# A change to a kernel

A Trainium2 kernel in Tile for eight cores. Each change is traced through the code before it is run; then its result is given, and at the end why.

## The inputs

From the reference program:

~~~python
kernel_name = 'mk_adaln_d1_jaxref_r4_645181'
~~~

The reference program's inputs, by name, type and shape, before any split over the cores:

~~~text
L0_attn_x: bfloat16 [16, 512, 256]
L0_attn_W_in: bfloat16 [512, 256]
L0_attn_W_state: bfloat16 [128, 256]
L0_attn_W_dt: bfloat16 [128, 256]
L0_attn_b_dt: bfloat16 [128]
L0_attn_A_log: bfloat16 [128]
L0_attn_W_C: bfloat16 [256, 128]
L0_attn_D: bfloat16 [256]
L0_attn_W_out: bfloat16 [256, 256]
L0_ffn_W_r: bfloat16 [256, 256]
L0_ffn_W_k: bfloat16 [256, 256]
L0_ffn_W_v: bfloat16 [256, 256]
L0_ffn_mu_r: bfloat16 [256]
L0_ffn_mu_k: bfloat16 [256]
L0_c: bfloat16 [16, 256]
L0_wmod: bfloat16 [256, 1536]
~~~

## The kernel

This version passes the check below. Lines that stand in the diff are not repeated here, as marked.

~~~python
import math
from concourse import bass, mybir
from concourse.libnrt import PhysicalAddress, get_dma_mask_from_physical, logical_to_physical_core_id
from concourse.masks import make_identity
BF = mybir.dt.bfloat16
F32 = mybir.dt.float32
ACT = mybir.ActivationFunctionType
ALU = mybir.AluOpType
ENG = mybir.EngineType
# ... lines 10 to 133 stand in the diff
    return n / 1.2 + (51.0 if psum else 93.0) + 93.0 * ptr
def pe(n, m=1):
    return m * max(n * 0.52, 27.0)
def kernel(tc, ins, outs):
    nc = tc.nc
    V, S, G, T = nc.vector, nc.scalar, nc.gpsimd, nc.tensor
    x = ins["L0_attn_x"]
    out = outs[0]
    P = Plan()
    op = P.op
    with (
        tc.sbuf_pool(name="w", bufs=1) as wp,
        tc.psum_pool(name="ps", bufs=1) as pp,
        tc.manual_schedule(),
    ):
        def wt(name, shape, dt=BF):
            return wp.tile(shape, dt, name=name)
        banks = {c: [pp.tile([128, 1024] if c == "pt" else [128, 512], BF if c == "pt" else F32, name=f"{c}{i}") for i in range(n)] for c, n in PSUM_BANKS.items()}
        xq = [wt(f"x{q}", [128, 2, 256]) for q in range(4)]
        w_in = wt("w_in", [128, 4, 256])
        w_sd = wt("w_sd", [128, 2, 256])
        w_c = wt("w_c", [128, 2, 128])
        w_o = wt("w_o", [128, 2, 256])
        w_r = wt("w_r", [128, 2, 256])
        w_k = wt("w_k", [128, 2, 256])
        w_v = wt("w_v", [128, 2, 256])
        wmod = wt("wmod", [128, 2, 1536])
        cT = wt("cT", [128, 2, 2])
        small = wt("small", [128, 8])
        def rows(name):
            return ins[name][:, :].rearrange("(k p) d -> p k d", p=128)
        def load_x(q):
            v = x[q // 2, 256 * (q % 2):256 * (q % 2) + 256, :]
# ... lines 167 to 174 stand in the diff
        load_x(1)
        nc.sync.dma_start(out=w_in[:, 2:4], in_=rows("L0_attn_W_in")[:, 2:4])
        nc.sync.dma_start(out=w_sd[:, 0, :], in_=ins["L0_attn_W_state"][:, :])
        nc.sync.dma_start(out=w_sd[:, 1, :], in_=ins["L0_attn_W_dt"][:, :])
        nc.sync.dma_start(out=w_in[:, 0:2], in_=rows("L0_attn_W_in")[:, 0:2])
        load_x(2)
        load_x(3)
        nc.sync.dma_start(out=w_o[:], in_=rows("L0_attn_W_out"))
        load_mod(2, 6)
        nc.sync.dma_start(out=w_c[:], in_=rows("L0_attn_W_C"))
# ... lines 185 to 191 stand in the diff
        G.memset(mhalf[:], -0.5)
        zero = wt("zero", [128, 1], F32)
        G.memset(zero[:], 0.0)
        h2T = [wt(f"h2T{b}", [128, 2, 514]) for b in range(2)]
        for b in range(2):
            G.memset(h2T[b][:, :, 0:2], 0.0)
        for i, n in enumerate(["L0_attn_b_dt", "L0_attn_A_log"]):
            G.dma_start(out=small[:, i:i + 1], in_=ins[n][:].rearrange("(p o) -> p o", o=1))
        for i, n in enumerate(["L0_attn_D", "L0_ffn_mu_r", "L0_ffn_mu_k"]):
            G.dma_start(out=small[:, 2 + 2 * i:4 + 2 * i], in_=ins[n][:].rearrange("(k p) -> p k", p=128))
# ... lines 202 to 211 stand in the diff
        tv = th_c[:].rearrange("p (k b) -> p k b", k=2)
        o_tanh = op({"act": (97., lambda: S.activation(out=th_c[:], in_=cTf, func=ACT.Tanh, scale=0.5))}, w=["thc"], at=AT["c"])
        op({"dve": (73., lambda: V.scalar_tensor_tensor(out=th_c[:], in0=th_c[:], scalar=1.0, in1=cTf, op0=ALU.add, op1=ALU.mult))}, r=["thc"], w=["thc"])
        for i in range(3):
            op({"dve": (71., lambda i=i: V.tensor_copy(sc[:, :, i, :], tv))}, r=["thc"], w=[f"sc{i}"])
            if i < 2:
                op({"dve": (73., lambda i=i: V.tensor_tensor(out=tv, in0=tv, in1=sc[:, :, i, :], op=ALU.subtract))}, r=[f"sc{i}"], w=["thc"])
# ... lines 219 to 225 stand in the diff
                for s in range(n):
                    for ko in range(2):
                        c0 = m0 * 256 + s * 128
                        T.matmul(ps.t[:, 6 * s:6 * s + 6], wmod[:, ko, c0:c0 + 128], sc[:, ko].rearrange("p i b -> p (i b)"), start=ko == 0, stop=ko == 1)
            op({"pe": (pe(6, 2 * n), mm)}, r=SC, w=[name + "p"], bank=[ps], at=at)
            op({"dve": (dve(6 * n), lambda: V.tensor_scalar(out=t3[:].rearrange("p s i b -> p (s i b)"), in0=ps.f(6 * n), scalar1=0.5, scalar2=None, op0=ALU.mult)),
                "act": (act(6 * n), lambda: S.mul(t3[:].rearrange("p s i b -> p (s i b)"), ps.f(6 * n), 0.5))}, r=[name + "p"], w=[name + "3"], bank=[ps])
            def add(e, a, b, o):
                return lambda: e.tensor_tensor(out=o, in0=a, in1=b, op=ALU.add)
            op({"dve": (80., add(V, t3[:, :, 2, :], t3[:, :, 1, :], r[:]))}, r=[name + "3"], w=[name])
            op({"dve": (80., add(V, r[:], t3[:, :, 0, :], r[:]))}, r=[name, name + "3"], w=[name])
            op({"dve": (71., lambda: V.tensor_scalar(out=r[:, plus:plus + 2, :], in0=r[:, plus:plus + 2, :], scalar1=1.0, scalar2=None, op0=ALU.add))}, r=[name], w=[name])
            return r
        def gate(v, key, name):
            a = wt(name, [128, 2, 2], F32)
            t = wt(name + "t", [128, 2, 2], F32)
            op({"pool": (185., lambda: G.tensor_scalar(out=t[:], in0=v, scalar1=0.0, scalar2=0.5, op0=ALU.is_ge, op1=ALU.subtract)),
                "dve": (72., lambda: V.tensor_scalar(out=t[:], in0=v, scalar1=0.0, scalar2=0.5, op0=ALU.is_ge, op1=ALU.subtract))}, r=[key], w=[name + "t"])
            op({"pool": (150., lambda: G.tensor_tensor(out=a[:], in0=t[:], in1=v, op=ALU.mult)),
                "dve": (72., lambda: V.tensor_tensor(out=a[:], in0=t[:], in1=v, op=ALU.mult))}, r=[key, name + "t"], w=[name])
            op({"pool": (185., lambda: G.tensor_scalar(out=a[:], in0=a[:], scalar1=0.125, scalar2=4.0, op0=ALU.max, op1=ALU.mult)),
                "dve": (72., lambda: V.tensor_scalar(out=a[:], in0=a[:], scalar1=0.125, scalar2=4.0, op0=ALU.max, op1=ALU.mult))}, r=[name], w=[name])
            op({"pool": (150., lambda: G.tensor_tensor(out=a[:], in0=t[:], in1=a[:], op=ALU.mult)),
                "dve": (72., lambda: V.tensor_tensor(out=a[:], in0=t[:], in1=a[:], op=ALU.mult))}, r=[name, name + "t"], w=[name])
            return a
        def norm(src, key, n, name, prio, at=0.0, bf=False):
# ... lines 252 to 258 stand in the diff
            for j in range(n):
                op({"dve": (75., lambda j=j: V.bn_aggr(out=mv[:, j, :], in_=st[:, j, :]))}, r=[f"{name}s{j}"], w=[f"{name}m{j}"], prio=prio)
            ms = [f"{name}m{j}" for j in range(n)]
            def pw():
# ... lines 263 to 291 stand in the diff
                        T.transpose(p.t[:, ci * 256 + r * 128:ci * 256 + (r + 1) * 128], src[:, k0 + r, ci * 128:(ci + 1) * 128], ident[:])
            op({"pe": (pe(128, 4), f)}, w=[name], bank=[p], at=at)
            return p
        moda = mod_cols(0, 2, "moda", AT["mod0"], 2)
        hT = [wt(f"hT{b}", [128, 2, 512]) for b in range(2)]
        hs = [wt(f"hs{b}", [128, 512]) for b in range(2)]
        sg = [wt(f"sg{b}", [128, 2, 512]) for b in range(2)]
        wgT = wt("wgT", [128, 2, 256])
        wsT = wt("wsT", [128, 2, 256])
# ... lines 301 to 314 stand in the diff
                    T.matmul(wbp.t[:, do * 256:(do + 1) * 256], w_in[:, eo, do * 128:(do + 1) * 128], wsT[:, eo, :], start=eo == 0, stop=eo == 1)
            op({"pe": (pe(256, 2), f)}, r=["wsT"], w=[f"wbp{do}"], bank=[wbp], at=AT["wu"])
            op(copyout(wbd[:, do, :], lambda do=do: wbp.t[:, do * 256:(do + 1) * 256], 256), r=[f"wbp{do}"], w=[f"wbd{do}"], bank=[wbp])
        for q in range(4):
            b, t0 = q // 2, 256 * (q % 2)
# ... lines 320 to 340 stand in the diff
        L = []
        op({"dve": (70., lambda: V.tensor_copy(scal[:, 0:2], small[:, 0:2]))}, w=["scal"], at=AT["alog"])
        op({"dve": (72., lambda: V.scalar_tensor_tensor(out=sp[:, 1:2], in0=scal[:, 1:2], scalar=-1.0, in1=scal[:, 1:2], op0=ALU.mult, op1=ALU.min))}, r=["scal"], w=["sp1"])
        op({"dve": (72., lambda: V.tensor_scalar(out=sp[:, 0:1], in0=scal[:, 1:2], scalar1=0.0, scalar2=1e-4, op0=ALU.max, op1=ALU.add))}, r=["scal"], w=["sp0"])
        L.append(op({"act": (95., lambda: S.activation(out=sp[:, 2:3], in_=sp[:, 1:2], func=ACT.Exp))}, r=["sp1"], w=["sp2"], after=[o_set6]))
        L.append(op({"act": (95., lambda: S.activation(out=sp[:, 3:4], in_=sp[:, 2:3], func=ACT.Ln, bias=1.0))}, r=["sp2"], w=["sp3"], after=[o_set6]))
# ... lines 347 to 380 stand in the diff
        op({"pe": (pe(128, 2), f)}, w=["wcp"], bank=[wcp], at=AT["wc"])
        op(copyout(wcT[:], lambda: wcp.t[:, 0:256], 256, True), r=["wcp"], w=["wcT"], bank=[wcp])
        def scaled(src, g, key, name, at):
            dg = wt(name, [128, 2, 2, 128])
            for r in range(2):
# ... lines 386 to 395 stand in the diff
                        T.matmul(pv[:, :, r, :], src[:, r, ci * 128:(ci + 1) * 128], dg[:, r], start=True, stop=True)
                op({"pe": (pe(256, 2), f)}, r=[f"{name}{r}{b}" for r in range(2) for b in range(2)], w=[f"{name}p{ci}"], bank=[ps], at=at)
                res.append(ps)
            return res
        wog = wt("wog", [128, 2, 2, 256])
        wod = wt("wod", [128, 2, 2, 256])
        for ci, ps in enumerate(scaled(w_o, ga, "ga", "dgo", AT["wo"])):
            op(scaleout(wod[:, ci].rearrange("p b e -> p (b e)"), lambda ps=ps: ps.f(), 512, scal[:, 2 + ci:3 + ci]), r=[f"dgop{ci}", "scal2"], w=[f"wod{ci}"], bank=[ps])
            op(copyout(wog[:, ci].rearrange("p b e -> p (b e)"), lambda ps=ps: ps.f(), 512), r=[f"dgop{ci}"], w=[f"wog{ci}"], bank=[ps])
        ab = {}
        for nm_, src, o in (("k", w_k, 2), ("r", w_r, 0)):
            p = wtrans(src, f"w{nm_}p", AT["w" + nm_])
            a_, b_ = wt("wA" + nm_, [128, 2, 256]), wt("wB" + nm_, [128, 2, 256])
            for ci in range(2):
                i = lambda p=p, ci=ci: p.t[:, ci * 256:(ci + 1) * 256]
                op(scaleout(a_[:, ci, :], i, 256, scal[:, 4 + o + ci:5 + o + ci], True), r=[f"w{nm_}p", "scal2"], w=[f"A{nm_}{ci}"], bank=[p])
                op(scaleout(b_[:, ci, :], i, 256, omu[:, o + ci:o + ci + 1], True), r=[f"w{nm_}p", "omu"], w=[f"B{nm_}{ci}"], bank=[p])
            ab[nm_] = (a_, b_)
        wvg = wt("wvg", [128, 2, 2, 256])
        for ci, ps in enumerate(scaled(w_v, gb, "gb", "dgv", AT["wv"])):
            op(scaleout(wvg[:, ci].rearrange("p b e -> p (b e)"), lambda ps=ps: ps.f(), 512, 0.5, ptr=0), r=[f"dgvp{ci}"], w=[f"wvg{ci}"], bank=[ps])
        gath = [wt(f"gath{k}", [128, 8, n, 256]) for k, (b, t0, n) in enumerate(CHUNKS)]
        mine = [wt(f"mine{k}", [128, n, 256]) for k, (b, t0, n) in enumerate(CHUNKS)]
        def send(k):
            b, t0, n = CHUNKS[k]
            ov = out[b::2, t0:t0 + n * 128, :].rearrange("r (j p) d -> j p r d", p=128)
            for arm in tc.SwitchCoreId([ENG.Pool, ENG.SP], n=512):
                rank = arm.logical % 8
                base = arm.logical - rank
                node = arm.node_id_4
                ph = [logical_to_physical_core_id(base + r, node, trn_type="TRN2") for r in range(8)]
                tgt = PhysicalAddress.from_phys(ph[0], node_id=node)
                mask = [get_dma_mask_from_physical(ph[r], ph[0]) if r else 0 for r in range(8)]
                if rank == 0:
                    cc.wait_entry_barrier(synchronizes=[gath[k][:]])
                    cc.wait_inc(cc.sems[k], sum(bin(m).count("1") for m in mask), acquire=[gath[k][:]])
                    for j in range(n):
                        nc.sync.dma_start(out=ov[j, :, 0], in_=mine[k][:, j])
                        nc.sync.dma_start(out=ov[j, :, 1:8], in_=gath[k][:, 1:8, j])
                else:
                    cc.remote_dma(gath[k][:, rank], mine[k][:], remote_sem=cc.sems[k], pid=tgt.pnc, routing_id=tgt.rid, dma_engine_mask=mask[rank])
        last_send = None
        for k, (b, t0, n) in enumerate(CHUNKS):
# ... lines 439 to 445 stand in the diff
            ka = wt(f"ka{k}", [128, 2, N])
            th = wt(f"th{k}", [128, n * 256], F32)
            rv = wt(f"rv{k}", [128, n * 256], F32)
            def f(k=k, b=b, t0=t0, n=n, po=po):
# ... lines 450 to 462 stand in the diff
                        T.matmul(po.t[:, j * 256:(j + 1) * 256], zT[:, do, j * 128:(j + 1) * 128], wog[:, do, b, :], start=False, stop=j == n - 1 and do == 1)
            op({"pe": (pe(256, 2 * n), f)}, r=[f"z{k}", f"D{k}", "wog0", "wog1"], w=[f"o{k}"], bank=[po], prio=pr_)
            op({"dve": (dve(256 * n), lambda n=n, po=po, x1=x1, xv=xv: V.tensor_tensor(out=x1[:], in0=po.f(n * 256).rearrange("p (j e) -> p j e", j=n), in1=xv, op=ALU.add))}, r=[f"o{k}"], w=[f"x1{k}"], bank=[po], prio=pr_)
            xh = norm(x1, f"x1{k}", n, f"b{k}", pr_)
# ... lines 467 to 473 stand in the diff
                def f(h=h, t0=t0, N=N, pk=pk, H=H):
                    A, B = ab["k"]
                    o = pk.t[:, h * N:(h + 1) * N]
                    for ci in range(2):
                        T.matmul(o, A[:, ci, h * 128:(h + 1) * 128], H[:, ci, 2 + t0:2 + t0 + N], start=ci == 0, stop=False)
# ... lines 479 to 485 stand in the diff
                    o = pr.t[:, j * 256:(j + 1) * 256]
                    s0 = t0 + j * 128
                    for ci in range(2):
                        T.matmul(o, H[:, ci, 2 + s0:2 + s0 + 128], A[:, ci, :], start=ci == 0, stop=False)
                        T.matmul(o, H[:, ci, 1 + s0:1 + s0 + 128], B[:, ci, :], start=False, stop=ci == 1)
                op({"pe": (pe(256, 4), f)}, r=hk + ["Ar0", "Ar1", "Br0", "Br1"], w=[f"r{k}{j}"], bank=[pr], prio=pr_)
            op({"act": (act(n * 256), lambda n=n, pr=pr, th=th: S.activation(out=th[:], in_=pr.f(n * 256), func=ACT.Tanh, scale=0.5))}, r=[f"r{k}{j}" for j in range(n)], w=[f"th{k}"], bank=[pr], prio=pr_, after=[o_set18])
            def f(k=k, b=b, n=n, pv=pv, ka=ka):
                for j in range(n):
                    for ci in range(2):
                        T.matmul(pv.t[:, j * 256:(j + 1) * 256], ka[:, ci, j * 128:(j + 1) * 128], wvg[:, ci, b, :], start=ci == 0, stop=ci == 1)
            op({"pe": (pe(256, 2 * n), f)}, r=[f"ka{k}", "wvg0", "wvg1"], w=[f"v{k}"], bank=[pv], prio=pr_)
            op({"dve": (dve(256 * n), lambda n=n, rv=rv, th=th, pv=pv: V.scalar_tensor_tensor(out=rv[:], in0=th[:], scalar=1.0, in1=pv.f(n * 256), op0=ALU.add, op1=ALU.mult))}, r=[f"th{k}", f"v{k}"], w=[f"rv{k}"], bank=[pv], prio=pr_)
            def fin(e, k=k, rv=rv, x1=x1):
                return lambda: e.tensor_tensor(out=mine[k][:].rearrange("p j e -> p (j e)"), in0=rv[:], in1=x1[:].rearrange("p j e -> p (j e)"), op=ALU.add)
# ... lines 501 to 505 stand in the diff
~~~

## The check

Each version is built for the chip and then run in the instruction-level simulator with its race detector on. The run must end, and the outputs must be finite and agree with the reference within bounds. A version can fail by a data race, a semaphore race, a deadlock, NaN or inf, wrong values, a read of memory that it has not written, or a refusal by the build. The simulator fills memory that was never written with NaN and refuses most reads of bytes that still belong to an earlier tile. Tile gives a tile its slot at its first write; tiles of one tag take their slots in the order in which the code first writes them, while other ready work may be reordered; a deadlock over slots is found when the kernel is built. The race detector takes semaphore waits and drains, with what follows from them, as order. Queue order serves between TensorE's matmuls and transposes, except in the row-tile case below; on another engine it does not order a compute instruction's write after an earlier compute instruction's read, whatever the distance. It also counts as data races, when nothing orders them, two engines on one PSUM bank and 32-partition quadrant, reads included; two matmuls from different row tiles of one tiling mode into one bank and quadrant; and two Pool instructions in which different Q7 cores both read or both write the same 16 partitions, the cores being counted from each operand's start partition. A wait on an engine's compute instruction covers its earlier compute instructions. Most reads of SBUF or PSUM bytes last written under another tensor's name are refused, padding included.

## Change 1, to the kernel above

~~~diff
--- before.py
+++ after.py
@@ -10,124 +10,71 @@
 E10M1 = math.exp(10.0) - 1.0
 CHUNKS = [(0, 0, 2), (0, 256, 2), (1, 0, 2), (1, 256, 1), (1, 384, 1)]
 NCH = len(CHUNKS)
-WARM0 = 20
+SEGS = [(0, 0, 256), (0, 256, 256), (1, 0, 512)]
+ENGS = ("pe", "dve", "act", "pool")
+ORDER = [
+    2, 5, 85, -36, 48, 9, 89, 93, 13, 97, 103, 17, 133, 21, 129, 25, 54, -3, 28, 56, 60, 34, 141, 137, 281, 147, 105, 109, -4, 116, 285, 37, 112, 41, 66,
+    45, 149, 221, 217, 421, 229, 126, 289, 122, 155, 225, -4, 76, 235, 156, 425, -1, 160, 170, 68, 166, 260, 177, -5, 268, 173, 181, 74, 428, 185, 191,
+    81, 266, 274, 237, 244, 241, -1, 248, 434, 278, 304, 437, 193, 294, 314, 298, 441, 445, 199, -4, 200, 204, 253, 451, 340, 336, 455, 257, 346, 209,
+    459, 213, 317, 467, 463, 480, 301, 499, 469, 495, 322, 491, 475, 479, 501, 485, 326, 349, -8, 368, 378, 308, 528, -4, 504, -1, 508, 575, 329, 354,
+    333, -5, 604, 518, 514, 521, 583, 358, 381, 526, 609, 579, 372, 386, 390, 534, 361, 365, 600, 612, 571, 588, 617, 712, 402, 393, 621, 625, 629, 404,
+    633, 639, 647, 412, 546, 717, 538, 708, 397, 816, 584, 720, 820, 542, 725, 643, 410, 594, 652, 825, 733, 924, 648, 418, 662, 928, 933, 729, 741, 658,
+    828, 737, 833, 747, 755, 548, 558, 936, 1016, 1021, 841, 751, 566, 562, 941, 664, 837, 945, 554, 668, 1012, 1024, 760, 684, 674, 756, 845, 680, 849,
+    677, 855, 863, 598, 692, 1029, 769, 765, 859, 949, 1033, 776, 690, 697, 772, 701, 782, 868, 864, 873, 785, 878, 792, 788, 800, 880, 798, 955, 957,
+    707, 1037, 1043, 884, 960, 900, 890, 805, 809, 893, 966, 896, 1047, 1048, 970, 906, 908, 1057, 913, 972, 917, 1054, 976, 982, 985, 815, 988, 1060,
+    1064, 996, 994, 1076, 1001, 1005, 1070, 923, 1075, 1084, 1082, 1089, 1093, 1011, 1099,
+]
+BANK_OF = [
+    0, 0, 1, 1, 0, 1, 1, 0, 2, 3, 1, 2, 3, 1, 3, 2, 0, 0, 0, 3, 1, 0, 1, 0, 0, 0, 3, 1, 2, 1, 1, 0, 3, 0, 1, 1, 0, 0, 2, 3, 0, 0, 1, 0, 1, 2, 0, 1, 0, 1,
+    3, 1, 2, 0,
+]
 PSUM_BANKS = {"pt": 2, "po": 2, "pm": 4}
 def input_shard_spec():
     ax = ("core_a", "core_b", "hbm")
     return {"L0_attn_x": (ax, None, None), "L0_c": (ax, None)}
 class Bank:
-    def __init__(self, cls):
-        self.cls, self.t, self.left = cls, None, 0
+    def __init__(self, plan, cls):
+        self.cls, self.t = cls, None
+        plan.banks.append(self)
     def f(self, n=512):
         return self.t[:, 0:n]
 class Op:
-    def __init__(self, eng, prio, r, w, banks):
-        self.eng, self.prio, self.r, self.w, self.banks = eng, prio, r, w, banks
-        self.succ, self.npred, self.ready, self.cp, self.at = [], 0, 0.0, 0.0, 0.0
+    def __init__(self, eng, prio, at, banks, r, w):
+        self.eng, self.prio, self.at, self.banks, self.r, self.w = eng, prio, at, banks, r, w
+        self.preds = set()
 class Plan:
     def __init__(self):
-        self.ops, self.writer, self.readers = [], {}, {}
+        self.ops, self.banks, self.writer, self.readers = [], [], {}, {}
     def op(self, eng, r=(), w=(), bank=(), prio=0.0, at=0.0, after=()):
-        o = Op(eng, prio, r, w, bank)
-        o.at = at
-        preds = set()
-        for k in r:
+        o = Op(eng, prio, at, bank, r, w)
+        for k in list(r) + list(w):
             if k in self.writer:
-                preds.add(self.writer[k])
+                o.preds.add(self.writer[k])
         for k in w:
-            if k in self.writer:
-                preds.add(self.writer[k])
-            preds.update(self.readers.get(k, ()))
-        preds.update(after)
+            o.preds.update(self.readers.get(k, ()))
+        o.preds.update(after)
         for k in r:
             self.readers.setdefault(k, []).append(o)
         for k in w:
             self.writer[k] = o
             self.readers[k] = []
-        preds.discard(o)
-        for p in preds:
-            p.succ.append(o)
-        o.npred = len(preds)
-        for b in bank:
-            b.left += 1
+        o.preds.discard(o)
         self.ops.append(o)
         return o
-    @staticmethod
-    def lat(a, b):
-        if a == b:
-            return 0.0 if a == "pe" else 125.0
-        if a == "pe":
-            return 200.0
-        return 160.0 if b == "pe" else 130.0
-    def run(self, banks):
-        for o in reversed(self.ops):
-            c = min(v[0] for v in o.eng.values())
-            o.cp = c + max([s.cp + 130.0 for s in o.succ], default=0.0)
-        free = {e: 0.0 for e in ("pe", "dve", "act", "pool")}
-        pools = {c: [(0.0, t) for t in ts] for c, ts in banks.items()}
-        fin = {}
-        ready = [o for o in self.ops if o.npred == 0]
-        preds_of = {}
-        for o in self.ops:
-            for s in o.succ:
-                preds_of.setdefault(s, []).append(o)
-        n = 0
-        while ready:
-            best = None
-            for o in ready:
-                bt = o.at
-                ok = True
-                for b in o.banks:
-                    if b.t is None:
-                        if not pools[b.cls]:
-                            ok = False
-                            break
-                        bt = max(bt, min(x[0] for x in pools[b.cls]) + 130.0)
-                if not ok:
-                    continue
-                for e, (c, fn) in o.eng.items():
-                    st = max([free[e], bt] + [fin[p][0] + self.lat(fin[p][1], e) for p in preds_of.get(o, ())])
-                    key = (max(st, free[e]) - free[e] > 1.0, 0)
-                    cand = (st, o, e, c, fn)
-                    if best is None:
-                        best = cand
-                        continue
-                    bst, bo, be, bc, _ = best
-                    if o is bo:
-                        if st + c < bst + bc:
-                            best = cand
-                        continue
-                    if e == be:
-                        pa, pb = o.cp + o.prio, bo.cp + bo.prio
-                        if pa > pb:
-                            if st <= bst + 0.5 * bc + 1.0:
-                                best = cand
-                        elif bst > st + 0.5 * c + 1.0:
-                            best = cand
-                    elif st < bst:
-                        best = cand
-            assert best is not None, "no bank left"
-            st, o, e, c, fn = best
-            for b in o.banks:
-                if b.t is None:
-                    i = min(range(len(pools[b.cls])), key=lambda i: pools[b.cls][i][0])
-                    b.t = pools[b.cls].pop(i)[1]
-            fn()
-            free[e] = st + c
-            fin[o] = (st + c, e)
-            for b in o.banks:
-                b.left -= 1
-                b.end = max(getattr(b, "end", 0.0), st + c)
-                if b.left == 0:
-                    pools[b.cls].append((b.end, b.t))
-            ready.remove(o)
-            n += 1
-            for s in o.succ:
-                s.npred -= 1
-                if s.npred == 0:
-                    ready.append(s)
-        assert n == len(self.ops)
-        return max(f for f, _ in fin.values())
+    def run(self, banks, fill):
+        for b, i in zip(self.banks, BANK_OF):
+            b.t = banks[b.cls][i]
+        done = set()
+        for v in ORDER:
+            if v < 0:
+                for _ in range(-v):
+                    fill()
+                continue
+            o = self.ops[v // 4]
+            assert all(p in done for p in o.preds)
+            done.add(o)
+            o.eng[ENGS[v % 4]][1]()
+        assert len(done) == len(self.ops)
 def dve(n, mode=1, ptr=0):
     return 62.0 + n / 0.96 / mode + 59.0 * ptr
 def act(n, psum=True, ptr=0):
@@ -167,8 +114,8 @@
             nc.sync.dma_start(out=xq[q][:], in_=v.rearrange("(j p) d -> p j d", j=2))
         def load_mod(a, b):
             nc.sync.dma_start(out=wmod[:, :, a * 256:b * 256], in_=rows("L0_wmod")[:, :, a * 256:b * 256])
-        for ko in range(2):
-            S.dma_start(out=cT[:, ko, :], in_=ins["L0_c"][:, ko * 128:(ko + 1) * 128].rearrange("b p -> p b"))
+        for ko, e in enumerate((S, nc.sync)):
+            e.dma_start(out=cT[:, ko, :], in_=ins["L0_c"][:, ko * 128:(ko + 1) * 128].rearrange("b p -> p b"))
         S.preload_act_table_set("silu_and_others")
         load_x(0)
         load_mod(0, 2)
@@ -185,7 +132,7 @@
         nc.sync.dma_start(out=w_k[:], in_=rows("L0_ffn_W_k"))
         nc.sync.dma_start(out=w_r[:], in_=rows("L0_ffn_W_r"))
         nc.sync.dma_start(out=w_v[:], in_=rows("L0_ffn_W_v"))
-        AT = dict(x0=2500., c=3500., mod0=4300., x1=4400., wg=4900., ws=5400., wd=5500., wu=5900., x2=6300., x3=6700., wo=7100., mod1=8700., wc=9000., wk=9400., wr=9800., wv=10200., bdt=3400., alog=4400., dmu=6500.)
+        AT = dict(x0=3200., c=3000., mod0=4300., x1=4400., wg=4900., ws=5400., wd=5500., wu=5900., x2=6300., x3=6700., wo=7100., mod1=8700., wc=9000., wk=9400., wr=9800., wv=10200., bdt=3400., alog=4400., dmu=6500.)
         ident = wt("ident", [128, 128])
         make_identity(nc, ident[:])
         mhalf = wt("mhalf", [128, 4], F32)
@@ -202,10 +149,9 @@
         scal = wt("scal", [128, 8], F32)
         omu = wt("omu", [128, 4], F32)
         b_dt = scal[:, 0:1]
-        POOL0 = 4100.0
-        dummy = Bank("pm")
-        for _ in range(WARM0):
-            op({"pe": (55.0, lambda: T.matmul(dummy.t[:, 0:128], ident[:], ident[:], start=True, stop=True))}, bank=[dummy], at=700.0, prio=-1e6)
+        def fill():
+            t = banks["po"][PSUM_BANKS["po"] - 1]
+            T.matmul(t[:, 0:128], ident[:], ident[:], start=True, stop=True)
         th_c = wt("th_c", [128, 4], F32)
         cTf = cT[:].rearrange("p k b -> p (k b)")
         sc = wt("sc", [128, 2, 3, 2])
@@ -219,7 +165,7 @@
         SC = ["sc0", "sc1", "sc2"]
         def mod_cols(m0, m1, name, at, plus):
             n = 2 * (m1 - m0)
-            ps = Bank("pm")
+            ps = Bank(P, "pm")
             t3 = wt(name + "3", [128, n, 3, 2], F32)
             r = wt(name, [128, n, 2], F32)
             def mm():
@@ -252,7 +198,6 @@
             st = wt(name + "st", [128, n, 6], F32)
             mv = wt(name + "mv", [128, n, 2], F32)
             rs = wt(name + "rs", [128, n], F32)
-            nm = wt(name + "nm", [128, n], F32)
             xh = wt(name + "xh", [128, n, 256])
             for j in range(n):
                 op({"dve": (335., lambda j=j: V.bn_stats(out=st[:, j, :], in_=src[:, j, :]))}, r=[key], w=[f"{name}s{j}"], prio=prio, at=at)
@@ -263,29 +208,28 @@
                 G.tensor_scalar(out=rs[:], in0=mv[:, :, 1], scalar1=1e-5, scalar2=None, op0=ALU.add)
                 G.tensor_tensor(out=rs[:], in0=rs[:], in1=mhalf[:, 0:n], op=ALU.pow)
             op({"pool": (280. + 345. + 160. * n, pw)}, r=ms, w=[name + "r"], prio=prio)
-            op({"dve": (71., lambda: V.scalar_tensor_tensor(out=nm[:], in0=mv[:, :, 0], scalar=-1.0, in1=rs[:], op0=ALU.mult, op1=ALU.mult))}, r=ms + [name + "r"], w=[name + "n"], prio=prio)
             for j in range(n):
                 def f(e, j=j):
-                    return lambda: e.tensor_scalar(out=xh[:, j, :], in0=src[:, j, :], scalar1=rs[:, j:j + 1], scalar2=nm[:, j:j + 1], op0=ALU.mult, op1=ALU.add)
-                op({"dve": (256. if bf else 323., f(V)), "pool": (527., f(G))}, r=[key, name + "r", name + "n"], w=[f"{name}x{j}"], prio=prio)
+                    return lambda: e.tensor_scalar(out=xh[:, j, :], in0=src[:, j, :], scalar1=mv[:, j, 0:1], scalar2=rs[:, j:j + 1], op0=ALU.subtract, op1=ALU.mult)
+                op({"dve": (256. if bf else 323., f(V)), "pool": (527., f(G))}, r=[key, name + "r"] + ms, w=[f"{name}x{j}"], prio=prio)
             return xh
         def transposes(xh, n, name, prio):
-            ps = Bank("pt")
+            ps = Bank(P, "pt")
             for j in range(n):
                 def f(j=j):
                     for h in range(2):
                         T.transpose(ps.t[:, h * 128 * n + j * 128:h * 128 * n + (j + 1) * 128], xh[:, j, h * 128:(h + 1) * 128], ident[:])
                 op({"pe": (pe(128, 2), f)}, r=[f"{name}x{j}"], w=[f"{name}T{j}"], bank=[ps], prio=prio)
             return ps
-        def affine(o, i, s, b):
-            return {"act": (act(o.shape[-1], True, 2), lambda: S.activation(out=o, in_=i(), func=ACT.Identity, scale=s, bias=b)),
-                    "dve": (dve(o.shape[-1], 2, 2), lambda: V.tensor_scalar(out=o, in0=i(), scalar1=s, scalar2=b, op0=ALU.mult, op1=ALU.add))}
+        def affine(o, i, n, s, b):
+            return {"act": (act(n, True, 2), lambda: S.activation(out=o, in_=i(), func=ACT.Identity, scale=s, bias=b)),
+                    "dve": (dve(n, 2, 2), lambda: V.tensor_scalar(out=o, in0=i(), scalar1=s, scalar2=b, op0=ALU.mult, op1=ALU.add))}
         def copyout(o, i, n, bf=False):
             return {"act": (act(n), lambda: S.copy(o, i())), "dve": (dve(n, 2 if bf else 1), lambda: V.tensor_copy(o, i()))}
         def scaleout(o, i, n, s, bf=False, ptr=1):
             return {"act": (act(n, True, ptr), lambda: S.mul(o, i(), s)), "dve": (dve(n, 2 if bf else 1, ptr), lambda: V.tensor_scalar(out=o, in0=i(), scalar1=s, scalar2=None, op0=ALU.mult))}
         def wtrans(src, name, at, k0=0):
-            p = Bank("pt")
+            p = Bank(P, "pt")
             def f():
                 for ci in range(2):
                     for r in range(2):
@@ -301,14 +245,14 @@
         wbd = wt("wbd", [128, 2, 256])
         wgp = wtrans(w_in, "wgp", AT["wg"], 2)
         op(copyout(wgT[:].rearrange("p a b -> p (a b)"), lambda: wgp.f(), 512, True), r=["wgp"], w=["wgT"], bank=[wgp])
-        wsp = Bank("pt")
+        wsp = Bank(P, "pt")
         for k in range(2):
             def f(k=k):
                 for eo in range(2):
                     T.transpose(wsp.t[:, eo * 256 + k * 128:eo * 256 + (k + 1) * 128], w_sd[:, k, eo * 128:(eo + 1) * 128], ident[:])
             op({"pe": (pe(128, 2), f)}, w=[f"wsp{k}"], bank=[wsp], at=AT["wd" if k else "ws"])
         op(copyout(wsT[:].rearrange("p a b -> p (a b)"), lambda: wsp.f(), 512, True), r=["wsp0", "wsp1"], w=["wsT"], bank=[wsp])
-        wbp = Bank("pm")
+        wbp = Bank(P, "pm")
         for do in range(2):
             def f(do=do):
                 for eo in range(2):
@@ -320,21 +264,20 @@
             xh = norm(xq[q], f"x{q}", 2, f"a{q}", 0.0, AT[f"x{q}"], True)
             ps = transposes(xh, 2, f"a{q}", 0.0)
             for h in range(2):
-                op(affine(hT[b][:, h, t0:t0 + 256], lambda ps=ps, h=h: ps.t[:, h * 256:(h + 1) * 256], moda[:, 2 + h, b:b + 1], moda[:, h, b:b + 1]),
+                op(affine(hT[b][:, h, t0:t0 + 256], lambda ps=ps, h=h: ps.t[:, h * 256:(h + 1) * 256], 256, moda[:, 2 + h, b:b + 1], moda[:, h, b:b + 1]),
                    r=["moda", f"a{q}T0", f"a{q}T1"], w=[f"hT{q}{h}"], bank=[ps])
-        def HT(b):
-            return [f"hT{q}{h}" for q in (2 * b, 2 * b + 1) for h in range(2)]
-        def silu_gate(b, prio, after):
-            res = []
-            for h in range(2):
-                pg = Bank("pm")
-                def f(h=h, pg=pg):
+        def HT(b, t0, n):
+            return [f"hT{2 * b + q}{h}" for q in range(t0 // 256, (t0 + n + 255) // 256) for h in range(2)]
+        def silu_gate(q, after):
+            b, t0 = q // 2, 256 * (q % 2)
+            pg = Bank(P, "pm")
+            def f():
+                for h in range(2):
                     for do in range(2):
-                        T.matmul(pg.f(), wgT[:, do, h * 128:(h + 1) * 128], hT[b][:, do, :], start=do == 0, stop=do == 1)
-                op({"pe": (pe(512, 2), f)}, r=HT(b) + ["wgT"], w=[f"g{b}{h}"], bank=[pg], prio=prio)
-                res.append(op({"act": (act(512), lambda h=h, pg=pg: S.activation(out=sg[b][:, h, :], in_=pg.f(), func=ACT.Silu))}, r=[f"g{b}{h}"], w=[f"sg{b}{h}"], bank=[pg], prio=prio, after=after))
-            return res
-        o_silu0 = silu_gate(0, 20000.0, [])
+                        T.matmul(pg.t[:, h * 256:(h + 1) * 256], wgT[:, do, h * 128:(h + 1) * 128], hT[b][:, do, t0:t0 + 256], start=do == 0, stop=do == 1)
+            op({"pe": (pe(256, 4), f)}, r=HT(b, t0, 256) + ["wgT"], w=[f"g{q}"], bank=[pg])
+            return op({"act": (act(512), lambda: S.activation(out=sg[b][:, :, t0:t0 + 256], in_=pg.f().rearrange("p (h t) -> p h t", h=2), func=ACT.Silu))}, r=[f"g{q}"], w=[f"sg{q}"], bank=[pg], after=after)
+        o_silu0 = [silu_gate(0, []), silu_gate(1, [])]
         o_set6 = op({"act": (1283., lambda: S.preload_act_table_set("natural_log_exp_and_others"))}, after=[o_tanh] + o_silu0)
         sp = wt("sp", [128, 4], F32)
         nrate = wt("nrate", [128, 1], F32)
@@ -347,34 +290,43 @@
         op({"dve": (130., lambda: V.tensor_scalar(out=nrate[:], in0=sp[:, 0:1], scalar1=sp[:, 3:4], scalar2=-1.0, op0=ALU.add, op1=ALU.mult))}, r=["sp0", "sp3"], w=["nrate"])
         dec = [wt(f"dec{b}", [128, 512], F32) for b in range(2)]
         ccs = [wt(f"cc{b}", [128, 512], F32) for b in range(2)]
-        for b in range(2):
-            pd, pb = Bank("pm"), Bank("pm")
-            for p_, c0, nm_ in ((pd, 128, "pd"), (pb, 0, "pb")):
-                def f(p_=p_, c0=c0, b=b):
-                    for do in range(2):
-                        T.matmul(p_.f(), wbd[:, do, c0:c0 + 128], hT[b][:, do, :], start=do == 0, stop=do == 1)
-                op({"pe": (pe(512, 2), f)}, r=["wbd0", "wbd1"] + HT(b), w=[f"{nm_}{b}"], bank=[p_])
-            d = dec[b]
-            parts = [(0, 256), (256, 256)] if b == 0 else [(0, 512)]
-            L.append(op({"act": (571., lambda d=d, pd=pd: S.activation(out=d[:], in_=pd.f(), func=ACT.Exp, bias=b_dt))}, r=[f"pd{b}", "scal"], w=[f"e{b}"], bank=[pd], after=[o_set6]))
-            op({"dve": (335., lambda d=d: V.tensor_scalar(out=d[:], in0=d[:], scalar1=0.0, scalar2=E10M1, op0=ALU.max, op1=ALU.min))}, r=[f"e{b}"], w=[f"e{b}"])
-            L.append(op({"act": (520., lambda d=d: S.activation(out=d[:], in_=d[:], func=ACT.Ln, bias=1.0))}, r=[f"e{b}"], w=[f"e{b}"], after=[o_set6]))
-            for t0, n in parts:
-                L.append(op({"act": (act(n, False, 1), lambda d=d, t0=t0, n=n: S.activation(out=d[:, t0:t0 + n], in_=d[:, t0:t0 + n], func=ACT.Exp, scale=nrate[:]))}, r=[f"e{b}", "nrate"], w=[f"d{b}{t0}"], after=[o_set6]))
-                op({"dve": (dve(n), lambda b=b, t0=t0, n=n, pb=pb: V.scalar_tensor_tensor(out=ccs[b][:, t0:t0 + n], in0=dec[b][:, t0:t0 + n], scalar=-1.0, in1=pb.t[:, t0:t0 + n], op0=ALU.add, op1=ALU.mult))}, r=[f"d{b}{t0}", f"pb{b}"], w=[f"cc{b}{t0}"], bank=[pb])
-                op({"dve": (dve(2 * n, 1, 1 if t0 else 0), lambda b=b, t0=t0, n=n: V.tensor_tensor_scan(out=hs[b][:, t0:t0 + n], data0=dec[b][:, t0:t0 + n], data1=ccs[b][:, t0:t0 + n], initial=hs[b][:, t0 - 1:t0] if t0 else 0.0, op0=ALU.mult, op1=ALU.subtract))},
-                   r=[f"d{b}{t0}", f"cc{b}{t0}"] + ([f"hs{b}0"] if t0 else []), w=[f"hs{b}{t0}"])
+        for b, t0, n in SEGS:
+            if n == 512:
+                pd, pb, off = Bank(P, "pm"), Bank(P, "pm"), 0
+            else:
+                pd = pb = Bank(P, "pm")
+                off = n
+            i = f"{b}{t0}"
+            def f(b=b, t0=t0, n=n, pd=pd):
+                for do in range(2):
+                    T.matmul(pd.f(n), wbd[:, do, 128:256], hT[b][:, do, t0:t0 + n], start=do == 0, stop=do == 1)
+            op({"pe": (pe(n, 2), f)}, r=["wbd0", "wbd1"] + HT(b, t0, n), w=["pd" + i], bank=[pd])
+            def f(b=b, t0=t0, n=n, pb=pb, off=off):
+                for do in range(2):
+                    T.matmul(pb.t[:, off:off + n], wbd[:, do, 0:128], hT[b][:, do, t0:t0 + n], start=do == 0, stop=do == 1)
+            op({"pe": (pe(n, 2), f)}, r=["wbd0", "wbd1"] + HT(b, t0, n), w=["pb" + i], bank=[pb])
+            d, c_ = dec[b][:, t0:t0 + n], ccs[b][:, t0:t0 + n]
+            L.append(op({"act": (act(n, True, 1), lambda d=d, pd=pd, n=n: S.activation(out=d, in_=pd.f(n), func=ACT.Exp, bias=b_dt))}, r=["pd" + i, "scal"], w=["e" + i], bank=[pd], after=[o_set6]))
+            def cl(e, d=d):
+                return lambda: e.tensor_scalar(out=d, in0=d, scalar1=0.0, scalar2=E10M1, op0=ALU.max, op1=ALU.min)
+            op({"dve": (dve(n, 2), cl(V))}, r=["e" + i], w=["e" + i])
+            L.append(op({"act": (act(n, False), lambda d=d: S.activation(out=d, in_=d, func=ACT.Ln, bias=1.0))}, r=["e" + i], w=["e" + i], after=[o_set6]))
+            L.append(op({"act": (act(n, False, 1), lambda d=d: S.activation(out=d, in_=d, func=ACT.Exp, scale=nrate[:]))}, r=["e" + i, "nrate"], w=["d" + i], after=[o_set6]))
+            op({"dve": (dve(n), lambda d=d, c_=c_, pb=pb, off=off, n=n: V.scalar_tensor_tensor(out=c_, in0=d, scalar=-1.0, in1=pb.t[:, off:off + n], op0=ALU.add, op1=ALU.mult))}, r=["d" + i, "pb" + i], w=["cc" + i], bank=[pb])
+            op({"dve": (dve(2 * n, 1, 1 if t0 else 0), lambda d=d, c_=c_, b=b, t0=t0, n=n: V.tensor_tensor_scan(out=hs[b][:, t0:t0 + n], data0=d, data1=c_, initial=hs[b][:, t0 - 1:t0] if t0 else 0.0, op0=ALU.mult, op1=ALU.subtract))},
+               r=["d" + i, "cc" + i] + ([f"hs{b}{SEGS[SEGS.index((b, t0, n)) - 1][1]}"] if t0 else []), w=["hs" + i])
         def HS(b, t0):
-            return f"hs{b}{t0 // 256 * 256}" if b == 0 else "hs10"
+            return [f"hs{b}{s}" for b_, s, n in SEGS if b_ == b and s <= t0 < s + n][0]
         o_set18 = op({"act": (1283., lambda: S.preload_act_table_set("silu_and_others"))}, after=L)
-        silu_gate(1, 0.0, [o_set18])
+        silu_gate(2, [o_set18])
+        silu_gate(3, [o_set18])
         op({"dve": (72., lambda: V.tensor_copy(scal[:, 2:8], small[:, 2:8]))}, w=["scal2"], at=AT["dmu"])
         op({"dve": (72., lambda: V.tensor_scalar(out=omu[:], in0=scal[:, 4:8], scalar1=-1.0, scalar2=1.0, op0=ALU.mult, op1=ALU.add))}, r=["scal2"], w=["omu"])
         modb = mod_cols(2, 6, "modb", AT["mod1"], 4)
         ga = gate(modb[:, 0:2], "modb", "ga")
         gb = gate(modb[:, 6:8], "modb", "gb")
         wcT = wt("wcT", [128, 256])
-        wcp = Bank("pt")
+        wcp = Bank(P, "pt")
         def f():
             for r in range(2):
                 T.transpose(wcp.t[:, r * 128:(r + 1) * 128], w_c[:, r, :], ident[:])
@@ -386,10 +338,10 @@
                 for b in range(2):
                     def f(e, r=r, b=b):
                         return lambda: e.tensor_scalar(out=dg[:, r, b, :], in0=ident[:], scalar1=g[:, r, b:b + 1], scalar2=zero[:], op0=ALU.mult, op1=ALU.add)
-                    op({"dve": (215., f(V)), "pool": (300., f(G))}, r=[key], w=[f"{name}{r}{b}"])
+                    op({"dve": (215., f(V)), "pool": (421., f(G))}, r=[key], w=[f"{name}{r}{b}"])
             res = []
             for ci in range(2):
-                ps = Bank("pm")
+                ps = Bank(P, "pm")
                 def f(ci=ci, ps=ps):
                     pv = ps.f().rearrange("p (b r e) -> p b r e", b=2, r=2)
                     for r in range(2):
@@ -439,7 +391,7 @@
             N = n * 128
             pr_ = 6000.0 * (NCH - 1 - k)
             xv = xq[2 * b + t0 // 256][:, (t0 // 128) % 2:(t0 // 128) % 2 + n]
-            po, py, pk, pr, pv = Bank("po"), Bank("pm"), Bank("pm"), Bank("pm"), Bank("pm")
+            po, py, pk, pr, pv = Bank(P, "po"), Bank(P, "pt"), Bank(P, "pm"), Bank(P, "pm"), Bank(P, "pm")
             zT = wt(f"zT{k}", [128, 2, N])
             x1 = wt(f"x1{k}", [128, n, 256], F32)
             kr = wt(f"kr{k}", [128, 2, N])
@@ -450,13 +402,13 @@
                 for j in range(n):
                     for do in range(2):
                         T.matmul(po.t[:, j * 256:(j + 1) * 256], hT[b][:, do, t0 + j * 128:t0 + j * 128 + 128], wod[:, do, b, :], start=j == 0 and do == 0, stop=False)
-            op({"pe": (pe(256, 2 * n), f)}, r=HT(b) + ["wod0", "wod1"], w=[f"D{k}"], bank=[po], prio=pr_)
+            op({"pe": (pe(256, 2 * n), f)}, r=HT(b, t0, N) + ["wod0", "wod1"], w=[f"D{k}"], bank=[po], prio=pr_)
             def f(k=k, b=b, t0=t0, N=N, py=py):
                 for h in range(2):
                     T.matmul(py.t[:, h * N:(h + 1) * N], wcT[:, h * 128:(h + 1) * 128], hs[b][:, t0:t0 + N], start=True, stop=True)
             op({"pe": (pe(N, 2), f)}, r=[HS(b, t0), "wcT"], w=[f"y{k}"], bank=[py], prio=pr_)
-            op({"dve": (dve(2 * N), lambda k=k, b=b, t0=t0, N=N, py=py, zT=zT: V.tensor_tensor(out=zT[:], in0=py.f(2 * N).rearrange("p (h t) -> p h t", h=2), in1=sg[b][:, :, t0:t0 + N], op=ALU.mult))},
-               r=[f"y{k}", f"sg{b}0", f"sg{b}1"], w=[f"z{k}"], bank=[py], prio=pr_)
+            op({"dve": (dve(2 * N, 2), lambda k=k, b=b, t0=t0, N=N, py=py, zT=zT: V.tensor_tensor(out=zT[:], in0=py.f(2 * N).rearrange("p (h t) -> p h t", h=2), in1=sg[b][:, :, t0:t0 + N], op=ALU.mult))},
+               r=[f"y{k}", f"sg{2 * b + t0 // 256}"], w=[f"z{k}"], bank=[py], prio=pr_)
             def f(k=k, b=b, n=n, po=po, zT=zT):
                 for j in range(n):
                     for do in range(2):
@@ -467,7 +419,7 @@
             ps = transposes(xh, n, f"b{k}", pr_)
             H = h2T[b]
             for h in range(2):
-                op(affine(H[:, h, 2 + t0:2 + t0 + N], lambda ps=ps, h=h, N=N: ps.t[:, h * N:(h + 1) * N], modb[:, 4 + h, b:b + 1], modb[:, 2 + h, b:b + 1]),
+                op(affine(H[:, h, 2 + t0:2 + t0 + N], lambda ps=ps, h=h, N=N: ps.t[:, h * N:(h + 1) * N], N, modb[:, 4 + h, b:b + 1], modb[:, 2 + h, b:b + 1]),
                    r=["modb"] + [f"b{k}T{j}" for j in range(n)], w=[f"H{k}{h}"], bank=[ps], prio=pr_)
             hk = [f"H{kk}{h}" for kk in ((k, k - 1) if t0 else (k,)) for h in range(2)]
             for h in range(2):
@@ -479,7 +431,9 @@
                         T.matmul(o, B[:, ci, h * 128:(h + 1) * 128], H[:, ci, 1 + t0:1 + t0 + N], start=False, stop=ci == 1)
                 op({"pe": (pe(N, 4), f)}, r=hk + ["Ak0", "Ak1", "Bk0", "Bk1"], w=[f"k{k}{h}"], bank=[pk], prio=pr_ + 1500)
             op({"act": (act(2 * N), lambda N=N, pk=pk, kr=kr: S.activation(out=kr[:].rearrange("p h t -> p (h t)"), in_=pk.f(2 * N), func=ACT.Relu))}, r=[f"k{k}0", f"k{k}1"], w=[f"kr{k}"], bank=[pk], prio=pr_)
-            op({"dve": (dve(2 * N, 2), lambda kr=kr, ka=ka: V.tensor_tensor(out=ka[:], in0=kr[:], in1=kr[:], op=ALU.mult))}, r=[f"kr{k}"], w=[f"ka{k}"], prio=pr_)
+            def sq(e, kr=kr, ka=ka):
+                return lambda: e.tensor_tensor(out=ka[:], in0=kr[:], in1=kr[:], op=ALU.mult)
+            op({"dve": (dve(2 * N, 2), sq(V)), "pool": (1217. if n == 2 else 679., sq(G))}, r=[f"kr{k}"], w=[f"ka{k}"], prio=pr_)
             for j in range(n):
                 def f(j=j, t0=t0, pr=pr, H=H):
                     A, B = ab["r"]
@@ -501,5 +455,4 @@
             op({"dve": (dve(256 * n), fin(V)), "pool": (1217. if n == 2 else 679., fin(G))}, r=[f"rv{k}", f"x1{k}"], w=[f"mine{k}"], prio=pr_)
             last_send = op({"pool": (600., lambda k=k: send(k))}, r=[f"mine{k}"], w=[f"sent{k}"], prio=pr_, after=[last_send] if last_send else [])
         with tc.collective(replica_groups=[list(range(8))], shared_outs=[g[:] for g in gath], sems=NCH) as cc:
-            est = P.run(banks)
-        print("planned end", est)
+            P.run(banks, fill)
~~~

### Trace

1. The diff, hunk by hunk.
- `ORDER`, `BANK_OF`: the greedy planner becomes a fixed replay. `SEGS` is added; `Bank` registers itself.
- `cT`: the second half loads from the sync queue. `AT` only changes times.
- The dummy bank goes; `fill()` writes `po[1]` columns 0:128 from `ident`.
- `norm`: `nm` is removed; the normalization is now (x-mean)*rs from `mv` and `rs`.
- `affine` takes `n`. `silu_gate` works per quarter, both halves in one pm bank.
- Scan chain: three segments; for batch 0, pd and pb share one bank.
- `py` moves from pm (F32) to pt (BF).
- `ka` may run on Pool; `HT` keys are narrowed.

2. Do the counts match the tables? Banks: moda, wgp, wsp, wbp, four transposes, two gates, 1+1+2 segment banks, two gates, modb, wcp, two dgo, wk, wr, two dgv make 24. Five chunks of six (po, py, pk, pr, pv, transpose) add 30. `BANK_OF` has 54 entries. Operations: 0-6 for c, 7-11 moda, 12-20 weights, 21-64 norms, 65-69 gates and table load, 70-75 scalars, 76-99 segments, 100 table load, up to 149 weights. Chunks take 27, 27, 27, 22, 22: starts 150, 177, 204, 231, 253, end 274. The last entry 1099 is op 274 on Pool, the last send. The numbering agrees.

3. Do the fills destroy a partial sum? They hit `po[1]`, which `BANK_OF` gives to chunk 1 (entry 30) and chunk 3 (entry 42). Chunk 1's D matmul is op 177, value 708. The last negative entry is the `-5` after 333, before 604 and well before 708. No fill falls between D and its evacuation. D then opens with `start=j == 0 and do == 0`, clearing the bank's bits, so fill data is overwritten. Fills read only `ident` and have no reader.

4. Is a po bank reused early? po[0]: 600, 612, 617; then 816, 828, 833; then 1012, 1024, 1029. po[1]: 708, 720, 725; then 924, 936, 941. The row `584, 720, 820, 542, 725, ... 733, 924` keeps that order. No overlap.

5. The pm banks.
- pm0: 28/34, 428/434, 504/518 and 514, 588/598, 788 and 792/798, 908/913, 996/1001.
- pm1: 76 and 68 with reads 74 and 81; 304, 308 with reads 314, 329; 372/393; 584/594; 684, 680/690; 800/805; 972, 976/982; 1076/1082.
- pm2: 260/266; 336, 340 with 346, 361; 412/418; 692/697; 880, 884/890; 988/994; 1084/1089.
- pm3: 268/274; 368/378; 508 with 521, 526; 404/410; 664, 668/674; 776, 772/782; 900, 896/906; 1060, 1064/1070.
The tight case is pm1: 372 must follow 329. The row runs `575, 329, 354, 333, -5, 604 ... 579, 372`, so it does. Each reader precedes the next occupant.

6. The pt banks.
- pt0: 48/54; 116, 112/126, 122; 244, 248/253, 257; 480/485; py0 604/609; py1 712/717; py2 820/825; py3 928/933; wr 548 with 558, 566, 562, 554; 868, 864/873, 878; 1048/1054, 1057.
- pt1: 56, 60/66; q1 156, 160 with 170, 166; q2 200, 204/209, 213; wk 528 with 534, 546, 538, 542; 652, 648/662, 658; py4 1016/1021; 756, 760/769, 765; 960/966, 970.
548 stands after 933 and 825; 756 after 1021. Reuse is sound in issue order, and Tile derives the waits from the accesses.

7. Do two groups in one bank clear one another's bits? In the split segments, one product's two matmuls finish inside one op before the other's `start=do == 0`. `start` clears bits, not data, as the Trainium skill's PSUM page states, and the finished product gets no later accumulating matmul. The same holds for the halves in `silu_gate`. ACT may read pd's columns near PE's write of pb, but they share one tile, and Tile serializes a same-bank pair of engines. Closed.

8. Are predecessors met? `run` asserts them. Samples: tanh 2 before 5; 25 (last split copy) before 28; 45 (moda) before 126 and 122; 463 (ga) before 499 and 501; 445 before 451; 707, 815, 923, 1011, 1099 keep the send chain. Engine residues exist in their dictionaries: 155 is Pool for op 38, and 1075 is Pool for op 268, which now offers `"pool"`.

9. Activation tables: silu 266 and 274 precede load 278; segment functions 294, 298, 314 to 390 precede 402; silu 410 and 418 and the later Tanh ops follow it. ACT keeps its queue order. Closed.

10. The new norm: `scalar1=mv[:, j, 0:1]` and `scalar2=rs[:, j:j + 1]` are both F32, so they share a dtype. (x-mean)*rs equals x*rs-mean*rs. `ms` is added to the reads. `nm` has no remaining use in the printed code.

11. Narrowed keys: `HT(1, 384, 128)` gives range(1, 2), thus q3; `HT(0, 0, 256)` gives q0. Segment 1's scan reads `hs[0][:, 255:256]` under key `hs00`. `HS(1, 384)` gives `hs10`. The gate key `sg{2*b+t0//256}` matches chunks 3 and 4 as sg3. All bytes are written before use.

12. Is `py` legal as a matmul output? `T.matmul(py.t[:, h * N:(h + 1) * N], ..., start=True, stop=True)` now writes a BF tile. The widest `py`, its two halves together, is 512 bf16 columns, 1 KiB, inside one bank. The skill's PSUM table gives fp32 as trn2 matmul output, with transposes the exception, so this is a real risk of refusal. No accumulation happens in bf16: each half is one complete matmul, so a low-precision-accumulation check has nothing to object to. VectorE may read bf16 PSUM at its element size, and the product lands in bf16 `zT` anyway, so rounding is small. No printed builder line rejects the dtype.

13. `ka` on Pool: `kr` and `ka` are SBUF tiles from `wt`, so there is no PSUM operand. The neighbouring Pool op is send 923; it reads `mine2`, a different tile. `kr` and `ka` start at the same partition, so each core stays on its own 16.

14. Weighing: tables, bank lifetimes, fills and dependencies close. The riskiest new access is `py` in bf16; it closes on values through `start=True, stop=True`, but its legality rests on the build, with the PSUM table against it. A refusal there would be met first. The forecast is a pass, with that refusal as the main alternative.

Verdict before the run: it passes the check (chance of passing: 62 in 100).

### Result

The version was refused by the build.

~~~text
AssertionError: matmul output must be fp32 out.dtype=bfloat16
~~~

## Trying a fix

Step 12 found it: `out.dtype=bfloat16` is `py.t`, a BF `pt` tile from `Bank(P, "pt")`. An F32 tile is needed; no `pm` bank is free across 712 to 717, so `po` serves, after 820 and 924 move and three class indices are set.

~~~diff
--- before.py
+++ after.py
@@ -19,5 +19,5 @@
     459, 213, 317, 467, 463, 480, 301, 499, 469, 495, 322, 491, 475, 479, 501, 485, 326, 349, -8, 368, 378, 308, 528, -4, 504, -1, 508, 575, 329, 354,
     333, -5, 604, 518, 514, 521, 583, 358, 381, 526, 609, 579, 372, 386, 390, 534, 361, 365, 600, 612, 571, 588, 617, 712, 402, 393, 621, 625, 629, 404,
-    633, 639, 647, 412, 546, 717, 538, 708, 397, 816, 584, 720, 820, 542, 725, 643, 410, 594, 652, 825, 733, 924, 648, 418, 662, 928, 933, 729, 741, 658,
+    633, 639, 647, 412, 546, 717, 538, 708, 397, 816, 584, 720, 542, 725, 820, 643, 410, 594, 652, 825, 733, 648, 418, 662, 928, 933, 924, 729, 741, 658,
     828, 737, 833, 747, 755, 548, 558, 936, 1016, 1021, 841, 751, 566, 562, 941, 664, 837, 945, 554, 668, 1012, 1024, 760, 684, 674, 756, 845, 680, 849,
     677, 855, 863, 598, 692, 1029, 769, 765, 859, 949, 1033, 776, 690, 697, 772, 701, 782, 868, 864, 873, 785, 878, 792, 788, 800, 880, 798, 955, 957,
@@ -26,5 +26,5 @@
 ]
 BANK_OF = [
-    0, 0, 1, 1, 0, 1, 1, 0, 2, 3, 1, 2, 3, 1, 3, 2, 0, 0, 0, 3, 1, 0, 1, 0, 0, 0, 3, 1, 2, 1, 1, 0, 3, 0, 1, 1, 0, 0, 2, 3, 0, 0, 1, 0, 1, 2, 0, 1, 0, 1,
+    0, 0, 1, 1, 0, 1, 1, 0, 2, 3, 1, 2, 3, 1, 3, 2, 0, 0, 0, 3, 1, 0, 1, 0, 0, 0, 3, 1, 2, 1, 1, 0, 3, 0, 1, 1, 0, 1, 2, 3, 0, 0, 1, 1, 1, 2, 0, 1, 0, 0,
     3, 1, 2, 0,
 ]
@@ -392,5 +392,5 @@
             pr_ = 6000.0 * (NCH - 1 - k)
             xv = xq[2 * b + t0 // 256][:, (t0 // 128) % 2:(t0 // 128) % 2 + n]
-            po, py, pk, pr, pv = Bank(P, "po"), Bank(P, "pt"), Bank(P, "pm"), Bank(P, "pm"), Bank(P, "pm")
+            po, py, pk, pr, pv = Bank(P, "po"), Bank(P, "po"), Bank(P, "pm"), Bank(P, "pm"), Bank(P, "pm")
             zT = wt(f"zT{k}", [128, 2, N])
             x1 = wt(f"x1{k}", [128, n, 256], F32)
~~~

All `py` outputs become fp32. On `po[0]` the order is 604/609, 600 to 617, 712/717, 816 to 833, 1016/1021, 1012 to 1029; on `po[1]` it is 708 to 725, 820/825, 928/933, 924 to 941. No occupancy overlaps and every fill precedes them. Both moved operations keep their predecessors earlier and users later, and 54 entries remain. A full `py` fills exactly 512 columns. The remaining risk is a second fault hidden by the refusal. Chance of passing: 87 in 100.

The patched version passed the check.

The run bears out the cause and the joint result of class, indices and order; none of the three hunks was tested alone, and the patched version was not run on a chip. The patch cures the fault. It gives up `py` on `pt`, and some overlap: among others, 712 now waits for the read by 617, 820 for the read by 725, and 924 for the read by 933. Class `"pm"` would serve too, with `ORDER` rearranged and class indices set.

## Why change 1 failed

On trn2 TensorE writes fp32 to PSUM, except in transposes, which write the input dtype; the Trainium skill's PSUM page states this, and the build enforces it. Before the change `py` was `Bank("pm")`, an F32 tile, and the printed users of `"pt"` banks issued `T.transpose`, which may write bf16. The two kinds of product were kept apart by bank class.

On a chip. The build refuses this version, so no program exists and nothing reaches a chip.

The trace in hindsight. Step 12 reached the deciding line and the deciding rule, then set the rule aside. It closed with "No printed builder line rejects the dtype", which treats the absence of a printed assertion as permission. The allocation line with `BF if c == "pt" else F32` was printed, and the y product is no transpose, so the exception could not apply. Step 14 then forecast a pass although it named this refusal as the main alternative.

Step 12's remark that the rounding would be small is beside the point, because the operand's legality comes first. Step 2's bank arithmetic (24 plus 30) and the op numbers hold. The run of the patched version showed no second fault behind the refusal.

To carry over. When a change moves a matmul's output to another PSUM bank class, look up that class's dtype in its allocation: on trn2 a matmul that is not a transpose must write fp32. If a skill page forbids the operand, count the version as faulty; that no builder check is printed does not make the operand legal.
